# A change to a kernel

A Trainium2 kernel in raw Bass. Each change is traced through the code before it is run; then its result is given, and at the end why.

## The inputs

From the reference program:

~~~python
kernel_name = 'mk_decoder_postln_d4_seqx_r8_f991a1'
~~~

The reference program's inputs, by name, type and shape:

~~~text
x: float32 [4, 512, 128]
ctx_1024: float32 [4, 154, 128]
mask_BxSxS2_fk1: float32 [4, 512, 154]
L0_attn_Wq: float32 [128, 128]
L0_attn_bq: float32 [128]
L0_attn_Wk: float32 [128, 128]
L0_attn_bk: float32 [128]
L0_attn_Wv: float32 [128, 128]
L0_attn_bv: float32 [128]
L0_attn_dist_emb: float32 [255, 8]
L0_attn_Wo: float32 [128, 128]
L0_attn_bo: float32 [128]
L0_attn_ln_gamma: float32 [128]
L0_attn_ln_beta: float32 [128]
L0_xattn_w_q: float32 [16, 128, 64]
L0_xattn_w_k: float32 [16, 128, 64]
L0_xattn_w_v: float32 [16, 128, 64]
L0_xattn_w_o: float32 [16, 64, 128]
L0_ffn_w1: float32 [512, 128]
L0_ffn_conv_w: float32 [512, 1, 3]
L0_ffn_conv_b: float32 [512]
L0_ffn_w2: float32 [128, 512]
L1_attn_W_Q: float32 [512, 128]
L1_attn_W_K: float32 [512, 128]
L1_attn_W_V: float32 [512, 128]
L1_attn_W_g_w: float32 [512, 128]
L1_attn_W_g_b: float32 [512]
L1_attn_W_O: float32 [128, 512]
L1_attn_decay_log: float32 [8]
L1_xattn_Wq: float32 [128, 128]
L1_xattn_bq: float32 [128]
L1_xattn_Wk: float32 [128, 128]
L1_xattn_bk: float32 [128]
L1_xattn_Wv: float32 [128, 128]
L1_xattn_bv: float32 [128]
L1_ffn_router_w: float32 [8, 128]
L1_ffn_experts_bias: float32 [8]
L1_ffn_w1: float32 [8, 128, 256]
L1_ffn_w3: float32 [8, 128, 256]
L1_ffn_w2: float32 [8, 256, 128]
L1_ffn_sw1: float32 [1, 128, 256]
L1_ffn_sw3: float32 [1, 128, 256]
L1_ffn_sw2: float32 [1, 256, 128]
L2_attn_W_qkv: float32 [128, 384]
L2_attn_b_qkv: float32 [384]
L2_attn_W_out: float32 [128, 128]
L2_attn_b_out: float32 [128]
L2_xattn_Wq_c: float32 [128, 128]
L2_xattn_bq_c: float32 [128]
L2_xattn_Wk_s: float32 [128, 128]
L2_xattn_bk_s: float32 [128]
L2_xattn_Wv_s: float32 [128, 128]
L2_xattn_bv_s: float32 [128]
L2_xattn_Wq_s: float32 [128, 128]
L2_xattn_bq_s: float32 [128]
L2_xattn_Wk_c: float32 [128, 128]
L2_xattn_bk_c: float32 [128]
L2_xattn_Wv_c: float32 [128, 128]
L2_xattn_bv_c: float32 [128]
L2_xattn_Wg: float32 [128, 256]
L2_xattn_bg: float32 [128]
L2_ffn_Wg: float32 [128, 8]
L2_ffn_W1: float32 [8, 128, 256]
L2_ffn_W2: float32 [8, 256, 128]
L3_attn_Wqkv: float32 [128, 384]
L3_attn_Wo: float32 [128, 128]
L3_ffn_wg: float32 [32, 128]
L3_ffn_w1: float32 [32, 128, 128]
L3_ffn_w2: float32 [32, 128, 128]
L3_ffn_w3: float32 [32, 128, 128]
L3_ffn_sw1: float32 [128, 128]
L3_ffn_sw2: float32 [128, 128]
L3_ffn_sw3: float32 [128, 128]
~~~

## The kernel

This version passes the check below. Parts that the changes do not touch are left out, as marked.

~~~python
from contextlib import ExitStack, contextmanager
import concourse.bass as bass
from concourse import mybir
F32 = mybir.dt.float32
BF16 = mybir.dt.bfloat16
I32 = mybir.dt.int32
U16 = mybir.dt.uint16
ALU = mybir.AluOpType
ACT = mybir.ActivationFunctionType
AX = mybir.AxisListType
P = 128
BATCH = 4
SEQ = 512
DIM = 128
TILES = BATCH * SEQ // P
TPB = SEQ // P
MEM = 154
MH = MEM // 2
# ... lines 19 to 22 left out
    def __init__(self, eng, sem, done=0):
        self.eng, self.sem, self.done, self.n = eng, sem, done, 0
# ... lines 25 to 31 left out
    def sem(name):
        sems.append(nc.alloc_semaphore(name))
        return sems[-1]
# ... lines 35 to 37 left out
def add_and_norm(nc, k, name):
    with layer(nc) as sem, nc.Block() as block:
# ... lines 40 to 77 left out
        def _(pe):
            for b in range(BATCH):
                pe.wait_ge(x_ready, b + 1)
                for t in range(TPB):
                    mm = nc.tensor.transpose(k.ps[:, b, t * P:(t + 1) * P], k.x[:, b * TPB + t, :], k.ident[:])
# ... lines 83 to 184 left out
                                                         op0=ALU.mult, op1=ALU.add)
                ins.then_inc(y_added, 1)
            dve.sem_inc(y_added, 2)
            nc.vector.memset(k.y[:], 0.0).then_inc(y_cleared, 1)
            gate(0, 0)
            with dve.Fori(0, pairs) as j:
                for i in range(8):
                    gate(8 * j + i + 1, (i + 1) % 4)
                    add(8 * j + i, 2 * j + i // 4, i % 4)
            for i in range(4 * rest):
                if i + 1 < 4 * rest:
                    gate(8 * pairs + i + 1, (i + 1) % 4)
                add(8 * pairs + i, 2 * pairs + i // 4, i % 4)
def l0_attn(nc, k):
    H, HD, HG, NI = 16, 8, 8, 16
    RB = SEQ // NI
    LB = P // NI
    NB = RB // 4
    NG = H // HG
    REL = SEQ - NI + P
    SCALE = HD ** -0.5
    at = [0]
    def take(n):
        at[0] += n
        return k.scratch[:, at[0] - n:at[0]]
    w = take(4 * DIM)
    qrep, krep = (take(H * P).rearrange("p (h c) -> p h c", h=H) for _ in range(2))
    repb = take(2 * H)
    cols = take(3)
    rows = take(3 * DIM).rearrange("p (n d) -> p n d", n=3)
    diag = take(NI)
    rel_q, rel_k = take(1024), take(1024)
    rel_t = take(REL)
    qT, kT = take(BATCH * SEQ), take(BATCH * SEQ)
    vT = take(2 * SEQ).rearrange("p (n l) -> p n l", n=2)
    v9 = take(TILES * H * 9).rearrange("p (t h d) -> p t h d", t=TILES, h=H)
    v_b = take(TPB * H * 9).rearrange("p (t h d) -> p t h d", t=TPB, h=H)
    kexp = take(H * SEQ).rearrange("p (g n h i) -> p g n h i", g=NG, n=RB, h=HG)
    qexp = take(HG * P).rearrange("p (n i h) -> p n i h", n=LB, h=HG)
    qhead = take(HG * P).rearrange("p (n i h) -> p n i h", n=LB, h=HG)
    a_rows = take(4 * SEQ).rearrange("p (n r) -> p n r", n=4)
    score = take(H * SEQ).rearrange("p (g h r) -> p g h r", g=NG, h=HG)
    probs = take(HG * SEQ).rearrange("p (h r) -> p h r", h=HG)
# ... lines 228 to 233 stand in the diff
    with layer(nc) as sem, nc.Block() as block:
        proj_loaded = sem("l0a_proj_loaded")
        w_loaded = sem("l0a_w_loaded")
        ones_set = sem("l0a_ones_set")
        proj_ready = sem("l0a_proj_ready")
        proj_copied = sem("l0a_proj_copied")
        v_staged = sem("l0a_v_staged")
        v_turned = sem("l0a_v_turned")
        v_copied = sem("l0a_v_copied")
        kexp_ready = sem("l0a_kexp_ready")
        kexp_taken = sem("l0a_kexp_taken")
        qexp_ready = sem("l0a_qexp_ready")
        qexp_taken = sem("l0a_qexp_taken")
        qhead_ready = sem("l0a_qhead_ready")
        rel_ready = sem("l0a_rel_ready")
        a_ready = sem("l0a_a_ready")
        a_copied = sem("l0a_a_copied")
        a_moved = [sem(f"l0a_a_moved{n}") for n in range(4)]
        b_ready = sem("l0a_b_ready")
        b_added = sem("l0a_b_added")
        dve_step = sem("l0a_dve_step")
        max_ready = sem("l0a_max_ready")
        probs_ready = sem("l0a_probs_ready")
# ... lines 257 to 262 stand in the diff
        oT_copied = sem("l0a_oT_copied")
        y_ready = sem("l0a_y_ready")
        UNITS = NG * TPB
        TURN_AT = (3, 4, 6, 7, 8, 10, 12, 13)
        LAST = BATCH * UNITS
        SPREAD_K_AT = (2, 3, 4, 5, 6, 7, 11, 13)
        @block.sync
        def _(sp):
            for t, src in ((w, "l0a_w"), (cols, "l0a_cols")):
                sp.dma_start(t, k.a[src]).then_inc(proj_loaded, 16)
            for t, src in ((qrep, "l0a_qrep"), (krep, "l0a_krep"), (repb, "l0a_repb"),
                           (diag, "l0a_diag"), (rel_q[:, 0:1023], "l0a_rel_q"), (rel_k[:, 0:1023], "l0a_rel_k")):
                sp.dma_start(t, k.a[src]).then_inc(w_loaded, 16)
            sp.dma_start(rows, k.a["l0a_rows"].unsqueeze(0).to_broadcast([P, 3, DIM])).then_inc(w_loaded, 16)
            with sp.Fori(0, BATCH * TPB) as tile:
                for hg in range(NG):
                    for n in range(LB):
                        sp.wait_ge(a_copied, tile * (NG * LB) + hg * LB + n + 8)
                        if n == 0:
                            sp.wait_ge(probs_ready, tile * (NG * LB) + hg * LB + n + 8)
                        sp.dma_start(score[n * NI:(n + 1) * NI, hg, :, :], a_rows[:, n % 4, :]).then_inc(a_moved[n % 4], 16)
        @block.tensor
        def _(pe):
            pe.sem_inc(b_ready, 1)
            pe.sem_inc(probs_turned, HG)
            pe.sem_inc(heads_summed, HG)
            pe.wait_ge(ones_set, 1)
            def spread_q(tile, hg, it, half):
                pe.wait_ge(qexp_taken, it * 2 + half + 1)
                for h in range(4):
                    mm = nc.tensor.matmul(k.ps[:, 7, h * P:(h + 1) * P], qrep[:, hg * HG + half * 4 + h, :], k.xT[:, bass.ds(tile * P, P)], start=True, stop=True)
                mm.then_inc(qexp_ready, 1)
            def spread_k(b, hg, n, bank=7):
                if bank == 7:
                    pe.wait_ge(kexp_taken, b * H + (hg * HG + n + 1))
                nc.tensor.matmul(k.ps[:, bank, :], krep[:, hg * HG + n, :], k.xT[:, bass.ds(b * SEQ, SEQ)], start=True, stop=True).then_inc(kexp_ready, 1)
            def rows_of(b, t, it, base, n):
                pe.wait_ge(a_copied, base + n + 6)
                if n == 0:
                    pe.wait_ge(qexp_taken, it * 2 + 3)
                    pe.wait_ge(qhead_ready, it + 1)
                nc.tensor.matmul(k.ps[:, n % 2, :], qhead[:, n, :, :], kT[:, bass.ds(b * SEQ, SEQ)], start=True, stop=False)
                nc.tensor.matmul(k.ps[:, n % 2, :], qexp[:, n, :, :], rel_q[:, bass.ds(t * (-P) + (511 - n * NI), SEQ)], start=False, stop=True).then_inc(a_ready, 1)
            def last_term(tile, hg, base, g):
                pe.wait_ge(b_added, base + g + 1)
                if g == 0:
                    pe.wait_ge(rel_ready, tile + 1)
                for n in range(4):
                    r = 4 * g + n
                    mm = nc.tensor.matmul(k.ps[:, 2 + g % 2, n * P:(n + 1) * P], rel_t[:, (RB - 1 - r) * NI:(RB - 1 - r) * NI + P], kexp[:, hg, r, :, :], start=True, stop=True)
                mm.then_inc(b_ready, 1)
            def turn(base, h):
                pe.wait_ge(probs_ready, base + h + HG + 1)
                pe.wait_ge(turned_copied, base + h - 1)
                for r in range(TPB):
                    mm = nc.tensor.transpose(k.ps[:, 4 + h % 2, r * P:(r + 1) * P], probs[:, h, r * P:(r + 1) * P], k.ident[:])
                mm.then_inc(probs_turned, 1)
# ... lines 320 to 330 stand in the diff
                for s in range(16):
                    if s < 8:
                        rows_of(b, t, it, base, s)
                    else:
                        last_term(tile, hg, base, s - 8)
                    if following and s in (8, 9):
                        if k_of is not None and s == 8:
                            pe.wait_ge(kexp_taken, k_of[0] * H + (k_of[1] * HG + 7))
                        spread_q(tile + hg, 1 - hg, it + 1, s - 8)
                    if k_of is not None and s in SPREAD_K_AT:
                        if s == 11:
                            pe.wait_ge(qexp_taken, it * 2 + 5)
# ... lines 343 to 348 stand in the diff
                        sum_head(1 - hg, it, base, TURN_AT.index(s - 2))
                if k_of is not None:
                    pe.wait_ge(kexp_taken, k_of[0] * H + (k_of[1] * HG + HG + 1))
            pe.wait_ge(ones_set, 1)
            pe.wait_ge(proj_loaded, 32)
            for b in range(BATCH + 1):
                if b < BATCH:
                    for n in range(3):
                        mm = nc.tensor.matmul(k.ps[:, b % 2 * 4 + n, :], w[:, n * DIM:(n + 1) * DIM], k.xT[:, b * SEQ:(b + 1) * SEQ], start=True, stop=True)
                    mm.then_inc(proj_ready, 1)
                if b:
                    pe.wait_ge(proj_copied, b)
                    for t in range(TPB):
                        mm = nc.tensor.transpose(k.ps[:, (b - 1) % 2 * 4 + 3, t * P:(t + 1) * P], vT[:, (b - 1) % 2, t * P:(t + 1) * P], k.ident[:])
                    mm.then_inc(v_turned, 1)
            pe.wait_ge(v_copied, BATCH)
            pe.wait_ge(w_loaded, 112)
            for half in range(2):
                spread_q(0, 0, 0, half)
            pe.wait_ge(qexp_taken, 3)
            for n in range(HG):
                if n >= 4:
# ... lines 371 to 397 stand in the diff
                    mm = nc.tensor.transpose(k.ps[:, b, t * P:(t + 1) * P], o[:, b * TPB + t, :], k.ident[:])
                mm.then_inc(o_turned, 1)
            for b in range(BATCH):
                pe.wait_ge(oT_copied, b + 1)
                for t in range(TPB):
                    mm = nc.tensor.matmul(k.ps[:, 4 + b, t * P:(t + 1) * P], oT[:, (b * TPB + t) * P:(b * TPB + t + 1) * P], w[:, 3 * DIM:4 * DIM], start=True, stop=True)
                mm.then_inc(y_ready, 1)
        @block.gpsimd
        def _(pool):
            nc.gpsimd.memset(v9[:, :, :, 8:9], 1.0).then_inc(ones_set, 1)
            def mask_q(at, hg):
                nc.gpsimd.tensor_tensor(qhead, qT[:, bass.ds(at, P)].rearrange("p (n i) -> p n i", i=NI).unsqueeze(3).to_broadcast([P, LB, NI, HG]),
                                        k.headmask[:, hg * HG:(hg + 1) * HG].unsqueeze(1).unsqueeze(1).to_broadcast([P, LB, NI, HG]), ALU.mult).then_inc(qhead_ready, 1)
            def window(t):
                nc.gpsimd.tensor_tensor(rel_t, rel_k[:, bass.ds(t * P + NI - 1, REL)], k.ones[:, 0:1].to_broadcast([P, REL]), ALU.mult).then_inc(rel_ready, 1)
            def stage_v(tile):
                nc.gpsimd.tensor_tensor(v_b.rearrange("p t h d -> p (t h d)"), v9[:, bass.ds(tile, TPB), :, :].rearrange("p t h d -> p (t h d)"), k.ones[:, 0:1].to_broadcast([P, TPB * H * 9]), ALU.mult).then_inc(v_staged, 1)
            def first_of_tile(tile):
                pool.wait_ge(a_ready, tile * (NG * LB) + LB)
                mask_q(tile * P, 1)
            def second_of_tile(tile, next_t):
                pool.wait_ge(a_ready, tile * (NG * LB) + 2 * LB)
                mask_q(tile * P + P, 0)
                pool.wait_ge(b_ready, tile * (NG * HG) + 2 * HG + 1)
                window(next_t)
            pool.wait_ge(proj_copied, BATCH)
            mask_q(0, 0)
            pool.wait_ge(w_loaded, 112)
            window(0)
            pool.wait_ge(v_copied, BATCH)
            stage_v(0)
            first_of_tile(0)
            with pool.Fori(0, BATCH - 1) as b:
                with pool.Fori(0, TPB - 1) as t:
                    second_of_tile(b * TPB + t, t + 1)
                    first_of_tile(b * TPB + t + 1)
                end = (b + 1) * TPB
                second_of_tile(end - 1, 0)
                first_of_tile(end)
                pool.wait_ge(heads_summed, end * (NG * HG) + HG)
                stage_v(end)
            with pool.Fori(0, TPB - 1) as t:
                second_of_tile(t + (BATCH - 1) * TPB, t + 1)
                first_of_tile(t + ((BATCH - 1) * TPB + 1))
        @block.scalar
        def _(act):
# ... lines 444 to 446 left out
            def copy_rows(base, b32, n, before):
                act.wait_ge(a_ready, base + n + 1)
                if n < 4 and before:
                    act.wait_ge(a_moved[n], b32)
                if n >= 4:
                    act.wait_ge(a_moved[n % 4], b32 + 16)
                nc.scalar.copy(a_rows[:, n % 4, :], k.ps[:, n % 2, :]).then_inc(a_copied, 1)
            def exp_head(hg, it, base, h):
                if h % 4 == 0:
                    act.wait_ge(max_ready, it * 2 + h // 4 - 1)
                act.wait_ge(probs_turned, base + h - HG + 1)
                nc.scalar.activation(probs[:, h, :], score[:, hg, h, :], ACT.Exp, bias=top[:, hg, h:h + 1], scale=SCALE).then_inc(probs_ready, 1)
            def unit(tile, hg, scores=True, before=True):
                it = tile * NG + hg
                base, b32 = it * HG, it * 32
                exps_first = (0, 0, 2, 5, 8, 8, 8, 8)
                h = 0
                for n in range(LB):
                    while before and h < exps_first[n]:
                        exp_head(1 - hg, it, base, h)
                        h += 1
                    if scores:
                        copy_rows(base, b32, n, before)
            for b in range(BATCH):
                act.wait_ge(proj_ready, b + 1)
                if b >= 2:
                    act.wait_ge(v_turned, b - 1)
                for n, t in enumerate((qT[:, b * SEQ:(b + 1) * SEQ], kT[:, b * SEQ:(b + 1) * SEQ], vT[:, b % 2, :])):
                    ins = nc.scalar.activation(t, k.ps[:, b % 2 * 4 + n, :], ACT.Identity, bias=cols[:, n:n + 1])
                ins.then_inc(proj_copied, 1)
                act.wait_ge(v_turned, b + 1)
                nc.scalar.copy(v9[:, b * TPB:(b + 1) * TPB, :, 0:8], k.ps[:, b % 2 * 4 + 3, :].rearrange("p (t h d) -> p t h d", t=TPB, h=H)).then_inc(v_copied, 1)
            unit(0, 0, before=False)
            with act.Fori(0, TILES - 1) as tile:
                unit(tile, 1)
                unit(tile + 1, 0)
            unit(TILES - 1, 1)
            unit(TILES, 0, scores=False)
            for b in range(BATCH):
                act.wait_ge(o_turned, b + 1)
                nc.scalar.copy(oT[:, b * SEQ:(b + 1) * SEQ], k.ps[:, b, :]).then_inc(oT_copied, 1)
        @block.vector
        def _(dve):
            dve.sem_inc(kexp_taken, 1)
# ... lines 491 to 496 stand in the diff
                dve.wait_ge(qexp_ready, it * 2 + half + 1)
                for h in range(4 * half, 4 * half + 4):
                    ins = nc.vector.scalar_tensor_tensor(out=qexp[:, :, :, h], in0=k.ps[:, 7, (h % 4) * P:(h % 4 + 1) * P].rearrange("p (n i) -> p n i", i=NI),
                                                         scalar=repb[:, hg * HG + h:hg * HG + h + 1], in1=diag.unsqueeze(1).to_broadcast([P, LB, NI]), op0=ALU.add, op1=ALU.mult)
                ins.then_inc(qexp_taken, 1)
            def add_last(hg, it, base, g):
                dve.wait_ge(b_ready, base + g + 2)
                if g == 0:
                    for n in range(4):
                        dve.wait_ge(a_moved[n], it * 32 + 32)
                part = score[:, hg, :, g * 4 * NI:(g + 1) * 4 * NI].rearrange("p h (n j) -> p n h j", n=4)
                nc.vector.tensor_tensor(part, k.ps[:, 2 + g % 2, :].rearrange("p (n h j) -> p n h j", n=4, h=HG), part, ALU.add).then_inc(b_added, 1)
            def find_max(hg, it, base):
                dve.wait_ge(b_added, base + HG + 2)
                for half in range(2):
                    part = top[:, hg, half * 4:half * 4 + 4]
                    nc.vector.tensor_reduce(part, score[:, hg, half * 4:half * 4 + 4, :], AX.X, ALU.max, negate=True).then_inc(dve_step, 1)
                    dve.wait_ge(dve_step, it * 2 + half + 1)
                    nc.vector.tensor_scalar(part, part, SCALE, None, ALU.mult).then_inc(max_ready, 1)
            def copy_turned(base, h):
# ... lines 517 to 533 stand in the diff
                for s in range(16):
                    if following and s in (8, 9):
                        take_q(1 - hg, it + 1, s - 8)
                    if k_of is not None and s in SPREAD_K_AT:
                        take_k(*k_of, SPREAD_K_AT.index(s))
                    if s >= 9:
# ... lines 540 to 568 stand in the diff
    with layer(nc) as sem, nc.Block() as block:
        dve_step = sem("l0n_dve_step")
        squared = sem("l0n_squared")
        centred = sem("l0n_centred")
        var_ready = sem("l0n_var_ready")
        rstd_ready = sem("l0n_rstd_ready")
        sq = k.scratch[:, SCRATCH - TILES * DIM:SCRATCH].rearrange("p (t d) -> p t d", t=TILES)
        stat, y3 = k.ln_stat, k.y
        def row(n):
            return rows[:, n:n + 1, :].to_broadcast([P, TILES, DIM])
        def col(n):
            return stat[:, n, :].unsqueeze(2).to_broadcast([P, TILES, DIM])
        @block.vector
        def _(dve):
            step = Chain(dve, dve_step)
            step(nc.vector.tensor_tensor(y3[:], y3[:], row(0), ALU.add))
            step(nc.vector.tensor_tensor(y3[:], y3[:], k.x[:], ALU.add))
            step(nc.vector.tensor_reduce(stat[:, 0, :], y3[:], AX.X, ALU.add))
            step(nc.vector.tensor_scalar(stat[:, 0, :], stat[:, 0, :], 1.0 / DIM, None, ALU.mult))
            nc.vector.tensor_tensor(y3[:], y3[:], col(0), ALU.subtract).then_inc(centred, 1)
            dve.wait_ge(squared, 1)
            step(nc.vector.tensor_reduce(stat[:, 1, :], sq, AX.X, ALU.add))
            nc.vector.tensor_scalar(stat[:, 1, :], stat[:, 1, :], 1.0 / DIM, 1e-12, ALU.mult, ALU.add).then_inc(var_ready, 1)
            dve.wait_ge(rstd_ready, 1)
            step(nc.vector.tensor_tensor(y3[:], y3[:], col(2), ALU.mult))
            step(nc.vector.tensor_tensor(y3[:], y3[:], row(1), ALU.mult))
            step(nc.vector.tensor_tensor(y3[:], y3[:], row(2), ALU.add))
        @block.scalar
        def _(act):
            act.wait_ge(centred, 1)
            nc.scalar.activation(sq, y3[:], ACT.Square).then_inc(squared, 1)
        @block.gpsimd
        def _(pool):
            pool.wait_ge(var_ready, 1)
            nc.gpsimd.tensor_tensor(stat[:, 2, :], stat[:, 1, :], k.minus_half[:], ALU.pow).then_inc(rstd_ready, 1)
def l0_xattn(nc, k):
    H, HD, U = 16, 64, 4
    UNITS = H // U
    PAIRS = H // 2
    NEG = 1e8
    at = [0]
    def take(n):
        at[0] += n
        return k.scratch[:, at[0] - n:at[0]]
# ... lines 613 to 697 left out
    NB = 4
    at[0] = left
# ... lines 700 to 702 left out
    probsT = take(NB * U * 2 * P)[:MH].rearrange("p (n c l) -> p n c l", n=NB, c=2 * U)
# ... lines 704 to 706 left out
    with layer(nc) as sem, nc.Block() as block:
# ... lines 708 to 714 left out
        rinv_ready = sem("l0x_rinv_ready")
# ... lines 716 to 727 left out
        def _(pe):
# ... lines 729 to 737 left out
            def turn(base, u):
# ... lines 739 to 741 left out
                for c in range(2 * U):
                    mm = nc.tensor.transpose(k.ps[:MH, 4 + c // 4, (c % 4) * P:(c % 4 + 1) * P], probs[:, g, c // 2, (c % 2) * MH:(c % 2 + 1) * MH], k.ident[:])
                mm.then_inc(probs_turned, 1)
            def sum_heads(b, it, base, t, g):
# ... lines 746 to 748 left out
                for c in range(2 * U):
                    mm = nc.tensor.matmul(y_bank(t), probsT[:, g, c, :], values[:, bass.ds(b * 2 + c % 2, 1), U * g + c // 2, :],
# ... lines 751 to 772 left out
        def _(pool):
            pool.sem_inc(y_taken, 2)
            pool.sem_inc(probs_ready, NB)
            with pool.Fori(0, TILES) as it:
                for u in range(UNITS):
                    pool.wait_ge(rinv_ready, it * UNITS + u + 1)
                    nc.gpsimd.tensor_tensor(probs[:, u], probs[:, u], rsum[:, u].unsqueeze(2).to_broadcast([P, U, MEM]), ALU.mult).then_inc(probs_ready, 1)
        @block.scalar
        def _(act):
# ... lines 782 to 789 left out
            def copy_turned(base, u):
# ... lines 791 to 793 left out
                nc.scalar.copy(probsT[:, g].rearrange("p (n c) l -> p n (c l)", n=2), k.ps[:MH, 4:6, :]).then_inc(turned_copied, 1)
# ... lines 795 to 819 left out
        def _(dve):
# ... lines 821 to 833 left out
            def invert(base, u):
                dve.wait_ge(exp_ready, base + u)
                g = (u - 1) % NB
                nc.vector.reciprocal(rsum[:, g], rsum[:, g]).then_inc(rinv_ready, 1)
# ... lines 838 to 846 left out
def l0_ffn(nc, k):
# ... lines 848 to 850 left out
    at = [0]
    def take(n, dt=F32):
        at[0] += n
        s = k.scratch[:, at[0] - n:at[0]]
        return s if dt == F32 else s.bitcast(dt)
# ... lines 856 to 872 left out
    with layer(nc) as sem, nc.Block() as block:
# ... lines 874 to 890 left out
        def _(act):
            nc.scalar.copy(identb, k.ident[:]).then_inc(ident_ready, 1)
# ... lines 893 to 913 left out
    with layer(nc) as sem, nc.Block() as block:
# ... lines 915 to 930 left out
        def _(pe):
            with pe.Fori(0, BATCH) as b:
                pe.wait_ge(x_quantised, b + 1)
                pe.wait_ge(y_taken, b * TPB + TPB)
                for t in range(TPB):
                    mm = nc.tensor.transpose(k.ps[:, 6 + t // 2, 2 * P + t % 2 * P:3 * P + t % 2 * P], xq[:, t, :], k.ident[:])
# ... lines 937 to 1014 left out
def l1_attn(nc, k):
    H, HD, W = 8, 64, 512
    PAIRS = H // 2
    EPS = 1e-6
    at = [0]
    def take(n):
        at[0] += n
        return k.scratch[:, at[0] - n:at[0]]
# ... lines 1023 to 1038 left out
    with layer(nc) as sem, nc.Block() as block:
# ... lines 1040 to 1059 left out
        def _(dve):
            nc.vector.memset(start[:, P:SEQ], 0.0)
            nc.vector.tensor_copy(start[:, 0:P], k.ident[:]).then_inc(p_step, 1)
# ... lines 1063 to 1066 left out
    with layer(nc) as sem, nc.Block() as block:
# ... lines 1068 to 1088 left out
        def _(pe):
            with pe.Fori(0, BATCH) as b:
# ... lines 1091 to 1123 left out
                for t in range(TPB):
                    for c in range(PAIRS):
                        mm = nc.tensor.transpose(k.ps[:, t, c * P:(c + 1) * P], o[:, t, c * P:(c + 1) * P], k.ident[:])
# ... lines 1127 to 1153 left out
        def _(dve):
            dve.sem_inc(head_taken, 2)
            with dve.Fori(0, BATCH) as b:
# ... lines 1157 to 1165 left out
                for h in range(H + 1):
# ... lines 1167 to 1172 left out
                    if h >= 1:
                        g = h - 1
                        sums = k.ps[:, 4 + g % 2, 0:TPB * (HD + 1)].rearrange("p (t d) -> p t d", t=TPB)
                        dve.wait_ge(heads_summed, b * H + g + 1)
                        step(nc.vector.tensor_scalar(rinv[:, g % 2, :].unsqueeze(2), sums[:, :, HD:HD + 1], EPS, 2.0, ALU.add, ALU.mult))
                        step(nc.vector.reciprocal(rinv[:, g % 2, :], rinv[:, g % 2, :]))
                        nc.vector.tensor_tensor(o[:, :, g * HD:(g + 1) * HD], sums[:, :, 0:HD], rinv[:, g % 2, :].unsqueeze(2).to_broadcast([P, TPB, HD]), ALU.mult).then_inc(head_taken, 1)
# ... lines 1180 to 1182 left out
def l1_xattn(nc, k):
    H, HD, U = 16, 8, 4
    UNITS = H // U
    NB = 4
    with layer(nc) as sem, nc.Block() as block:
# ... lines 1188 to 1203 left out
        at = [0]
        def take(n):
            at[0] += n
            return k.scratch[:, at[0] - n:at[0]]
# ... lines 1208 to 1216 left out
        probsT = take(NB * U * 2 * P)[:MH].rearrange("p (n c l) -> p n c l", n=NB, c=2 * U)
# ... lines 1218 to 1230 left out
        def _(pe):
# ... lines 1232 to 1252 left out
            def turn(base, u):
# ... lines 1254 to 1256 left out
                for c in range(2 * U):
                    mm = nc.tensor.transpose(k.ps[:MH, 4 + c // 4, (c % 4) * P:(c % 4 + 1) * P], probs[:, g, c // 2, (c % 2) * MH:(c % 2 + 1) * MH], k.ident[:])
                mm.then_inc(probs_turned, 1)
            def sum_heads(b, it, base, half, g):
# ... lines 1261 to 1263 left out
                for c in range(2 * U):
                    h = U * g + c // 2
                    mm = nc.tensor.matmul(k.ps[:, 6 + half, h * 9:h * 9 + 9], probsT[:, g, c, :], v9[:, bass.ds(b, 1), c % 2, h, :], start=(c % 2 == 0), stop=(c % 2 == 1))
# ... lines 1267 to 1321 left out
        def _(dve):
# ... lines 1323 to 1331 left out
            def copy_turned(base, u):
# ... lines 1333 to 1335 left out
                nc.vector.tensor_copy(probsT[:, g].rearrange("p (n c) l -> p n (c l)", n=2), k.ps[:MH, 4:6, :]).then_inc(turned_copied, 1)
# ... lines 1337 to 1339 left out
            def divide(it, base, half):
                dve.wait_ge(heads_summed, base + NB)
                sums = k.ps[:, 6 + half, 0:H * 9].rearrange("p (h d) -> p h d", h=H)
                nc.vector.reciprocal(rinv.unsqueeze(2), sums[:, :, 8:9]).then_inc(r_step, 1)
                dve.wait_ge(r_step, it)
                nc.vector.tensor_tensor(k.y[:, bass.ds(it - 1, 1), :].rearrange("p o (h d) -> p (o h) d", h=H), sums[:, :, 0:8], rinv.unsqueeze(2).to_broadcast([P, H, 8]), ALU.mult).then_inc(o_taken, 1)
            def tile(it, half, first=False):
# ... lines 1347 to 1351 left out
                if not first:
                    divide(it, base, 1 - half)
# ... lines 1354 to 1360 left out
            divide(TILES, TILES * UNITS, 1)
# ... lines 1362 to 1414 left out
def l2_attn(nc, k):
    H, HD, WIN, N = 16, 8, 32, 16
    G = N // 4
    NEG = -1e30
    at = [0]
    def take(n):
        at[0] += n
        return k.scratch[:, at[0] - n:at[0]]
# ... lines 1423 to 1438 left out
    with layer(nc) as sem, nc.Block() as block:
# ... lines 1440 to 1444 left out
        v_copied = sem("l2a_v_copied")
# ... lines 1446 to 1453 left out
        o_ready = sem("l2a_o_ready")
# ... lines 1455 to 1469 left out
        def _(pe):
# ... lines 1471 to 1481 left out
            def finish(b, score_next, project_next):
# ... lines 1483 to 1486 left out
                for n in range(N):
                    mm = nc.tensor.transpose(k.ps[:, 4 + n // 4, (n % 4) * P:(n % 4 + 1) * P], attn[:, n, :], k.ident[:])
# ... lines 1489 to 1498 left out
                mm.then_inc(o_ready, 1)
# ... lines 1500 to 1510 left out
            pe.wait_ge(v_copied, 1)
# ... lines 1512 to 1529 left out
        def _(act):
# ... lines 1531 to 1539 left out
            def finish(b, score_next, project_next):
# ... lines 1541 to 1547 left out
                act.wait_ge(o_ready, b + 1)
# ... lines 1549 to 1553 left out
            nc.scalar.activation(vT.rearrange("p (b l) -> p b l", b=BATCH)[:, :, 0:VW], k.ps[:, 0:BATCH, 0:VW], ACT.Identity, bias=vb[:, 0:1]).then_inc(v_copied, 1)
# ... lines 1555 to 1602 left out
def l2_xattn(nc, k):
    SCALE = DIM ** -0.5
    at = [0]
    def take(n):
        at[0] += n
        return k.scratch[:, at[0] - n:at[0]]
# ... lines 1609 to 1658 left out
    with layer(nc) as sem, nc.Block() as block:
# ... lines 1660 to 1663 left out
        v_copied = sem("l2x_v_copied")
# ... lines 1665 to 1687 left out
        def _(pe):
            with pe.Fori(0, BATCH) as b:
# ... lines 1690 to 1703 left out
                for a in range(2):
                    for t in range(TPB):
                        mm = nc.tensor.transpose(k.ps[:MH, a, t * P:(t + 1) * P], p1[:, t, a * MH:(a + 1) * MH], k.ident[:])
                mm.then_inc(p1_turned, 1)
                pe.wait_ge(p2_ready, b + 1)
                for r in range(TPB):
                    for a in range(2):
                        mm = nc.tensor.transpose(k.ps[:, 3 + r // 2, (r % 2) * MEM + a * MH:(r % 2) * MEM + (a + 1) * MH], p2[:, a, r * P:(r + 1) * P], k.ident[:MH, :MH])
# ... lines 1712 to 1720 left out
                pe.wait_ge(v_copied, b + 1)
# ... lines 1722 to 1766 left out
        def _(dve):
            with dve.Fori(0, BATCH) as b:
                step = Chain(dve, dve_step, b * 10)
                dve.wait_ge(v_ready, b + 1)
                nc.vector.tensor_tensor(vc, tiles(k.ps[:, 2, :]), rows[:, 1:2, :].to_broadcast([P, TPB, DIM]), ALU.add).then_inc(v_copied, 1)
# ... lines 1772 to 1797 left out
def l2_ffn(nc, k):
# ... lines 1799 to 1808 left out
    with layer(nc) as sem, nc.Block() as block:
# ... lines 1810 to 1819 left out
        prob, cmp, tie, sel, base, tmp, oh = (buf(i) for i in range(7))
# ... lines 1821 to 1833 left out
        def _(pe):
# ... lines 1835 to 1844 left out
            nc.tensor.matmul(k.ps[:, 2, 0:n], k.before[:], tie, start=True, stop=True)
# ... lines 1846 to 1909 left out
def l3_attn(nc, k):
    H, HD, NS = 16, 8, 4
    at = [0]
    def take(n):
        at[0] += n
        return k.scratch[:, at[0] - n:at[0]]
# ... lines 1916 to 1934 left out
    v_b = kT.rearrange("p (t h d) -> p t h d", t=TPB, h=H)
    probsT = qT.rearrange("p (n r) -> p n r", n=NS)
# ... lines 1937 to 1941 left out
    with layer(nc) as sem, nc.Block() as block:
# ... lines 1943 to 1949 left out
        v_copied = sem("l3a_v_copied")
# ... lines 1951 to 1962 left out
        def _(pe):
            pe.wait_ge(w_loaded, 48)
            for b in range(BATCH):
# ... lines 1966 to 1976 left out
                if b >= 2:
                    pe.wait_ge(v_copied, b - 1)
                for t in range(TPB):
                    mm = nc.tensor.transpose(k.ps[:, 6 + b % 2, t * P:(t + 1) * P], vT[:, b % 2, t * P:(t + 1) * P], k.ident[:])
# ... lines 1981 to 1986 left out
        def _(act):
            act.wait_ge(ones_set, 1)
            for b in range(BATCH):
# ... lines 1990 to 1992 left out
                nc.scalar.copy(v9[:, b * TPB:(b + 1) * TPB, :, 0:8], k.ps[:, 6 + b % 2, :].rearrange("p (t h d) -> p t h d", t=TPB, h=H)).then_inc(v_copied, 1)
# ... lines 1994 to 2046 left out
    with layer(nc) as sem, nc.Block() as block:
# ... lines 2048 to 2056 left out
        rinv_ready = sem("l3a_rinv_ready")
        sums_copied = sem("l3a_sums_copied")
        sums_turned = sem("l3a_sums_turned")
# ... lines 2060 to 2063 left out
        HH = H // 2
        @block.tensor
        def _(pe):
# ... lines 2067 to 2075 left out
            def turn(u0, u, h):
                pe.wait_ge(probs_ready, u0 + (u + NS + 1))
                pe.wait_ge(copied[h % 2], u0 + (u + 1))
                for r in range(TPB):
                    mm = nc.tensor.transpose(k.ps[:, 4 + h % 2, r * P:(r + 1) * P], probs[:, h % NS, r * P:(r + 1) * P], k.ident[:])
                mm.then_inc(probs_turned, 1)
            def sum_head(it, u0, u, h):
# ... lines 2083 to 2086 left out
                for r in range(TPB):
                    mm = nc.tensor.matmul(k.ps[at:at + V, 6 + h // HH, n * P:(n + 1) * P], v_b[:, r, h, :], probsT[:, h % NS, r * P:(r + 1) * P], start=(r == 0), stop=(r == TPB - 1))
                mm.then_inc(heads_summed, 1)
            def turn_sums(done, half):
                pe.wait_ge(sums_copied, done + 1)
                for n in range(2):
                    mm = nc.tensor.transpose(k.ps[:, 6 + half, (2 + n) * P:(3 + n) * P], o_rows[:, half, n * P:(n + 1) * P], k.ident[:])
                mm.then_inc(sums_turned, 1)
            def tile(b, it, first):
                u0 = it * H
                for i in range(H):
# ... lines 2098 to 2101 left out
                    if i == 6 and not first:
                        turn_sums(it * 2 - 1, 1)
                    if i == HH + 6:
                        turn_sums(it * 2, 0)
                    score(b, it, u0, i, first)
            with pe.Fori(0, BATCH) as b:
# ... lines 2108 to 2116 left out
                turn_sums(end * 2 - 1, 1)
            pe.wait_ge(o_taken, 2 * TILES + 1)
            for b in range(BATCH):
                for t in range(TPB):
                    mm = nc.tensor.transpose(k.ps[:, b, t * P:(t + 1) * P], o[:, b * TPB + t, :], k.ident[:])
# ... lines 2122 to 2128 left out
        def _(pool):
            def stage_v(at):
                nc.gpsimd.tensor_tensor(v_b[:, :, :, 0:9].rearrange("p t h d -> p (t h) d"), v9[:, bass.ds(at, TPB), :, :].rearrange("p t h d -> p (t h) d"), k.ones[:, 0:1].unsqueeze(2).to_broadcast([P, TPB * H, 9]), ALU.mult).then_inc(v_staged, 1)
# ... lines 2132 to 2136 left out
            nc.gpsimd.memset(v_b, 0.0).then_inc(v_cleared, 1)
# ... lines 2138 to 2153 left out
        def _(act):
# ... lines 2155 to 2160 left out
            def copy_turned(it, u, h):
                act.wait_ge(probs_turned, it * H + (u + NS + 1))
                act.wait_ge(heads_summed, it * H + (u + 1))
                nc.scalar.copy(probsT[:, h % NS, :], k.ps[:, 4 + h % 2, :]).then_inc(copied[1], 2)
# ... lines 2165 to 2178 left out
        def _(dve):
# ... lines 2180 to 2184 left out
            def copy_turned(it, u, h):
                dve.wait_ge(probs_turned, it * H + (u + NS + 1))
                dve.wait_ge(heads_summed, it * H + (u + 1))
                nc.vector.tensor_copy(probsT[:, h % NS, :], k.ps[:, 4 + h % 2, :]).then_inc(copied[0], 2)
            def copy_sums(it, u, half):
                dve.wait_ge(heads_summed, it * H + (u + NS + 1))
                nc.vector.tensor_copy(o_rows[:, half, :], k.ps[:, 6 + half, 0:2 * P]).then_inc(sums_copied, 1)
            def divide(at, done, half):
                dve.wait_ge(sums_turned, done + 1)
                sums = k.ps[:, 6 + half, 2 * P:4 * P].rearrange("p (h d) -> p h d", h=HH)
                nc.vector.reciprocal(rinv[:, half, 0:HH].unsqueeze(2), sums[:, :, 8:9]).then_inc(rinv_ready, 1)
                dve.wait_ge(rinv_ready, done + 1)
                nc.vector.tensor_tensor(o[:, bass.ds(at, 1), half * 64:(half + 1) * 64].rearrange("p o (h d) -> p (o h) d", h=HH), sums[:, :, 0:8], rinv[:, half, 0:HH].unsqueeze(2).to_broadcast([P, HH, 8]), ALU.mult).then_inc(o_taken, 1)
            def tile(it, first):
                for i in range(H):
# ... lines 2200 to 2202 left out
                    if not first and i == 4:
                        copy_sums(it, -1, 1)
                    if not first and i == 6:
                        divide(it - 1, it * 2 - 1, 1)
                    if i == HH + 4:
                        copy_sums(it, HH - 1, 0)
                    if i == HH + 6:
                        divide(it, it * 2, 0)
            with dve.Fori(0, BATCH) as b:
# ... lines 2212 to 2216 left out
                copy_sums(end, -1, 1)
                divide(end - 1, end * 2 - 1, 1)
# ... lines 2219 to 2263 left out
def l3_ffn(nc, k):
# ... lines 2265 to 2271 left out
    with layer(nc) as sem, nc.Block() as block:
# ... lines 2273 to 2280 left out
        score, group, gtop, keepg, goh, gtmp, masked, oh, tmp, sel, top, base = (
            buf(0), buf(1, TILES * G), buf(2, TILES), buf(3, TILES * G), buf(4, TILES * G), buf(5, TILES * G),
            buf(6), buf(7), buf(8), buf(9), buf(10, TILES), buf(11))
# ... lines 2284 to 2288 left out
        def _(pe):
# ... lines 2290 to 2294 left out
            nc.tensor.matmul(k.ps[:, 1, :], k.before[:], sel, start=True, stop=True)
# ... lines 2296 to 2344 left out
def decoder(nc, a, out, first=0, last=12):
    ctx = ExitStack()
    with ctx:
# ... lines 2348 to 2352 left out
        k.ctx = ctx.enter_context(nc.sbuf_tensor("ctx_rows", [P, BATCH, 2, DIM], F32))
        k.ctxT = ctx.enter_context(nc.sbuf_tensor("ctx_turned", [P, BATCH * MEM], F32))
        k.ident = ctx.enter_context(nc.sbuf_tensor("ident", [P, P], F32))
# ... lines 2356 to 2360 left out
        k.before = ctx.enter_context(nc.sbuf_tensor("before", [P, P], F32))
# ... lines 2362 to 2364 left out
        k.ps = ctx.enter_context(nc.psum_tensor("banks", [P, 8, 512], F32))
# ... lines 2366 to 2377 left out
def prologue(nc, k, ctx):
    a = k.a
    with layer(nc) as sem, nc.Block() as block:
# ... lines 2381 to 2390 left out
        def _(pool):
# ... lines 2392 to 2395 left out
            nc.gpsimd.affine_select(out=k.before[:], in_=k.ones[:], compare_op=ALU.is_gt, fill=0.0, base=0,
                                    pattern=[[1, P]], channel_multiplier=-1)
            nc.gpsimd.affine_select(out=k.ident[:], in_=k.ones[:], compare_op=ALU.is_equal, fill=0.0, base=0,
                                    pattern=[[-1, P]], channel_multiplier=1).then_inc(ident_ready, 1)
        @block.tensor
        def _(pe):
            pe.wait_ge(ident_ready, 1)
            pe.wait_ge(loaded, 48)
            for b in range(BATCH):
                for t in range(TPB):
                    mm = nc.tensor.transpose(k.ps[:, b, t * P:(t + 1) * P], k.x[:, b * TPB + t, :], k.ident[:])
                mm.then_inc(turned, 1)
            for b in range(BATCH):
                for h in range(2):
                    mm = nc.tensor.transpose(k.ps[:, 4 + b // 2, (b % 2) * MEM + h * MH:(b % 2) * MEM + (h + 1) * MH], k.ctx[:MH, b, h, :], k.ident[:MH, :MH])
# ... lines 2411 to 2512 left out
~~~

## The check

Each version is built for the chip and then run in the instruction-level simulator with its race detector on. The run must end, and the outputs must be finite and agree with the reference within bounds. A version can fail by a data race, a semaphore race, a deadlock, NaN or inf, wrong values, a read of memory that it has not written, or a refusal by the build. The simulator fills memory that was never written with NaN and refuses most reads of bytes that still belong to an earlier tile.

## Change 1, to the kernel above

~~~diff
--- before.py
+++ after.py
@@ -228,6 +228,7 @@
     probsT = take(2 * SEQ).rearrange("p (n r) -> p n r", n=2)
     top = take(H).rearrange("p (g h) -> p g h", g=NG)
     rinv = take(HG)
+    sum_rows = take(2 * P)
     assert at[0] <= SCRATCH, at[0]
     o = k.y
     oT = kexp.rearrange("p g n h i -> p (g n h i)")[:, 0:TILES * DIM]
@@ -257,6 +258,9 @@
         probs_turned = sem("l0a_probs_turned")
         turned_copied = sem("l0a_turned_copied")
         heads_summed = sem("l0a_heads_summed")
+        sums_cleared = sem("l0a_sums_cleared")
+        sums_copied = sem("l0a_sums_copied")
+        sums_turned = sem("l0a_sums_turned")
         rinv_ready = sem("l0a_rinv_ready")
         o_ready = sem("l0a_o_ready")
         o_turned = sem("l0a_o_turned")
@@ -320,11 +324,18 @@
             def sum_head(hg, it, base, h):
                 pe.wait_ge(turned_copied, base + h + 1)
                 if h == 0:
-                    pe.wait_ge(o_ready, it)
+                    pe.wait_ge(sums_copied, it)
+                at, n = 32 * (h % 4), h // 4
                 for r in range(TPB):
-                    mm = nc.tensor.matmul(k.ps[:, 6, h * 9:h * 9 + 9], probsT[:, h % 2, r * P:(r + 1) * P], v_b[:, r, hg * HG + h, :], start=(r == 0), stop=(r == TPB - 1))
+                    mm = nc.tensor.matmul(k.ps[at:at + 9, 6, n * P:(n + 1) * P], v_b[:, r, hg * HG + h, :], probsT[:, h % 2, r * P:(r + 1) * P], start=(r == 0), stop=(r == TPB - 1))
                 mm.then_inc(heads_summed, 1)
-            def unit(b, t, hg, before=True, following=True, k_of=None, v_first=False):
+            def turn_sums(it):
+                pe.wait_ge(sums_copied, it)
+                pe.wait_ge(o_ready, it - 1)
+                for n in range(2):
+                    mm = nc.tensor.transpose(k.ps[:, 6, (2 + n) * P:(3 + n) * P], sum_rows[:, n * P:(n + 1) * P], k.ident[:])
+                mm.then_inc(sums_turned, 1)
+            def unit(b, t, hg, before=True, two_before=True, following=True, k_of=None, v_first=False):
                 tile = b * TPB + t
                 it = tile * NG + hg
                 base = it * HG
@@ -343,6 +354,8 @@
                         spread_k(*k_of, SPREAD_K_AT.index(s))
                     if before and s in TURN_AT:
                         turn(base, TURN_AT.index(s))
+                    if two_before and s == TURN_AT[1]:
+                        turn_sums(it)
                     if before and s - 2 in TURN_AT:
                         if s == TURN_AT[0] + 2 and v_first:
                             pe.wait_ge(v_staged, b + 1)
@@ -371,27 +384,30 @@
                     pe.wait_ge(kexp_taken, n - 2)
                 spread_k(0, 0, n, bank=n % 4)
             pe.wait_ge(kexp_taken, HG + 1)
-            unit(0, 0, 0, before=False, k_of=(0, 1))
+            pe.wait_ge(sums_cleared, 1)
+            unit(0, 0, 0, before=False, two_before=False, k_of=(0, 1))
+            unit(0, 0, 1, two_before=False, v_first=True)
             with pe.Fori(0, BATCH - 1) as b:
-                unit(b, 0, 1, v_first=True)
-                unit(b, 1, 0)
                 with pe.Fori(1, TPB - 1) as t:
-                    unit(b, t, 1)
-                    unit(b, t + 1, 0)
+                    for hg in range(NG):
+                        unit(b, t, hg)
+                unit(b, TPB - 1, 0)
                 unit(b, TPB - 1, 1, k_of=(b + 1, 0))
                 unit(b + 1, 0, 0, k_of=(b + 1, 1))
+                unit(b + 1, 0, 1, v_first=True)
             b = BATCH - 1
-            unit(b, 0, 1, v_first=True)
-            unit(b, 1, 0)
             with pe.Fori(1, TPB - 1) as t:
-                unit(b, t, 1)
-                unit(b, t + 1, 0)
+                for hg in range(NG):
+                    unit(b, t, hg)
+            unit(b, TPB - 1, 0)
             unit(b, TPB - 1, 1, following=False)
+            turn_sums(LAST)
             for h in range(HG):
                 turn(LAST * HG, h)
                 if h:
                     sum_head(1, LAST, LAST * HG, h - 1)
             sum_head(1, LAST, LAST * HG, HG - 1)
+            turn_sums(LAST + 1)
             pe.wait_ge(o_ready, LAST + 1)
             for b in range(BATCH):
                 for t in range(TPB):
@@ -491,6 +507,7 @@
             dve.sem_inc(qexp_taken, 1)
             dve.sem_inc(b_added, 2)
             dve.sem_inc(turned_copied, HG)
+            dve.sem_inc(sums_copied, 1)
             dve.sem_inc(o_ready, 1)
             dve.wait_ge(w_loaded, 112)
             def take_q(hg, it, half):
@@ -517,17 +534,20 @@
                 dve.wait_ge(probs_turned, base + h + 1)
                 dve.wait_ge(heads_summed, base + h - 1)
                 nc.vector.tensor_copy(probsT[:, h % 2, :], k.ps[:, 4 + h % 2, :]).then_inc(turned_copied, 1)
-            def divide(tile, hg, it, base):
+            def copy_sums(base):
                 dve.wait_ge(heads_summed, base + HG)
-                sums = k.ps[:, 6, 0:HG * 9].rearrange("p (h d) -> p h d", h=HG)
+                nc.vector.tensor_copy(sum_rows, k.ps[:, 6, 0:2 * P]).then_inc(sums_copied, 1)
+            def divide(tile, hg, it):
+                dve.wait_ge(sums_turned, it - 1)
+                sums = k.ps[:, 6, 2 * P:4 * P].rearrange("p (h d) -> p h d", h=HG)
                 nc.vector.reciprocal(rinv.unsqueeze(2), sums[:, :, 8:9]).then_inc(rinv_ready, 1)
-                dve.wait_ge(rinv_ready, it)
+                dve.wait_ge(rinv_ready, it - 1)
                 nc.vector.tensor_tensor(o[:, bass.ds(tile, 1), hg * 64:(hg + 1) * 64].rearrange("p o (h d) -> p (o h) d", h=HG), sums[:, :, 0:8], rinv.unsqueeze(2).to_broadcast([P, HG, 8]), ALU.mult).then_inc(o_ready, 1)
             def take_k(b, hg, n, bank=7):
                 dve.wait_ge(kexp_ready, b * H + (hg * HG + n + 1))
                 nc.vector.scalar_tensor_tensor(out=kexp[:, hg, :, n, :], in0=k.ps[:, bank, :].rearrange("p (n i) -> p n i", i=NI),
                                                scalar=repb[:, H + hg * HG + n:H + hg * HG + n + 1], in1=diag.unsqueeze(1).to_broadcast([P, RB, NI]), op0=ALU.add, op1=ALU.mult).then_inc(kexp_taken, 1)
-            def unit(b, t, hg, before=True, following=True, k_of=None):
+            def unit(b, t, hg, before=True, two_before=True, following=True, k_of=None):
                 tile = b * TPB + t
                 it = tile * NG + hg
                 base = it * HG
@@ -540,29 +560,39 @@
                         add_last(hg, it, base, s - 9)
                     if before and s in TURN_AT:
                         copy_turned(base, TURN_AT.index(s))
+                    if two_before and s == TURN_AT[1]:
+                        divide(tile - 1, hg, it)
                 add_last(hg, it, base, 7)
                 find_max(hg, it, base)
                 if before:
-                    divide(tile - 1 + hg, 1 - hg, it, base)
+                    copy_sums(base)
             for half in range(2):
                 take_q(0, 0, half)
             for n in range(HG):
                 take_k(0, 0, n, bank=n % 4)
-            unit(0, 0, 0, before=False, k_of=(0, 1))
+            dve.wait_ge(v_copied, BATCH)
+            nc.vector.memset(k.ps[:, 6, 0:2 * P], 0.0).then_inc(sums_cleared, 1)
+            unit(0, 0, 0, before=False, two_before=False, k_of=(0, 1))
+            unit(0, 0, 1, two_before=False)
             with dve.Fori(0, BATCH - 1) as b:
-                with dve.Fori(0, TPB - 1) as t:
-                    unit(b, t, 1)
-                    unit(b, t + 1, 0)
+                with dve.Fori(1, TPB - 1) as t:
+                    for hg in range(NG):
+                        unit(b, t, hg)
+                unit(b, TPB - 1, 0)
                 unit(b, TPB - 1, 1, k_of=(b + 1, 0))
                 unit(b + 1, 0, 0, k_of=(b + 1, 1))
+                unit(b + 1, 0, 1)
             b = BATCH - 1
-            with dve.Fori(0, TPB - 1) as t:
-                unit(b, t, 1)
-                unit(b, t + 1, 0)
+            with dve.Fori(1, TPB - 1) as t:
+                for hg in range(NG):
+                    unit(b, t, hg)
+            unit(b, TPB - 1, 0)
             unit(b, TPB - 1, 1, following=False)
+            divide(TILES - 1, 0, LAST)
             for h in range(HG):
                 copy_turned(LAST * HG, h)
-            divide(TILES - 1, 1, LAST, LAST * HG)
+            copy_sums(LAST * HG)
+            divide(TILES - 1, 1, LAST + 1)
             for b in range(BATCH):
                 dve.wait_ge(y_ready, b + 1)
                 nc.vector.tensor_copy(k.y[:, b * TPB:(b + 1) * TPB, :], k.ps[:, 4 + b, :].rearrange("p (t d) -> p t d", t=TPB))
~~~

### Trace

1. Hunks in order.
 - `sum_rows = take(2 * P)`: 256 more floats of scratch.
 - Three semaphores: `sums_cleared`, `sums_copied`, `sums_turned`.
 - PE `sum_head`: output turns from `ps[:, 6, h*9..]` into `ps[at:at+9, 6, n*P..]`, operands swapped; its wait goes from `o_ready` to `sums_copied`.
 - PE `turn_sums`: `sum_rows` into bank 6, columns 256:512.
 - PE `unit`: `turn_sums(it)` at s=4. PE loops regrouped, tail extended.
 - DVE: `sums_copied` seeded with 1; `copy_sums`; `divide` reads bank 6 columns 256:512 and moves to s=4 of the next unit but one; a bank 6 memset; loops regrouped.

2. Space. The printed takes come to 41339 floats before and 41595 after. `SCRATCH` is on a left-out line and guarded by an assert, so no total against the limit can be formed. Growth is 1 KiB.

3. Is the new matmul legal and right? `lhsT` is `v_b[:, r, head, :]`, [128, 9]; `rhs` is `probsT`, [128, 128]; the output is [9, 128] at partition 0, 32, 64 or 96. `l3_attn` has an output `k.ps[at:at + V, ...]` of the same style, and the Trainium skill (TensorE) names those four starts as column tiles. For h=5, at=32, n=1. The transpose of n=1 puts partition 32+d in column 256+128+32+d = 256+32*5+d, which is what `rearrange("p (h d) -> p h d", h=HG)` with width 32 reads. Values and the row sum at d=8 land correctly.

4. Do partitions 9..31 of each quadrant hold anything bad? `copy_sums` reads all 128 partitions. `nc.vector.memset(k.ps[:, 6, 0:2 * P], 0.0)` writes them and PE passes `pe.wait_ge(sums_cleared, 1)` before any `sum_head`. The matmuls name nine partitions, so the others stay zero. Before the memset, bank 6 was last read by ACT for batch 3; `dve.wait_ge(v_copied, BATCH)` covers that, since that copy is later on ACT's queue. Initialised.

5. Accumulation bits. Each `sum_head` issues its four matmuls r=0..3 without another instruction between. `turn_sums` stands at s=4, between groups. h and h+4 share a quadrant, but the first group is closed when the second starts, and only bits are cleared. No partial sum is lost.

6. Counts. `sums_copied` starts at 1, and `copy_sums` runs in units 1..31 and in the tail. Unit 1: `sum_head` needs 1, met. Unit 2: `turn_sums(2)` needs `sums_copied`>=2 (unit 1's copy) and `o_ready`>=1 (seed). `divide` in unit 2 needs `sums_turned`>=1 and `rinv_ready`>=1. Unit 3: `o_ready`>=2, from unit 2's divide. Tail: `turn_sums(32)` needs `sums_copied` 32 (1+31) and `o_ready` 31 (1+30); `divide(.., LAST)` needs `sums_turned` 31 (30+1). `turn_sums(33)` needs 33 and 32, supplied by the final copy and that divide. Final `o_ready` is 33 = LAST+1. All exact.

7. Loops. For b=0: units (0,0,0), (0,0,1), then t=1,2 both halves, (3,0), (3,1), then (b+1,0,0), (b+1,0,1). PE and DVE take the same order; it runs 0..31. `v_first` goes to (b,0,1) and waits `v_staged` b+1, as before. `divide(tile - 1, hg, it)` names the unit two back: unit 2 is (1,0), so tile 0, hg 0. Correct.

8. Deadlock? At s=4 PE does `turn(base, 1)` and then `turn_sums`, whose waits belong to the preceding DVE unit. DVE at s=4 does `copy_turned` 1, then `divide`. Nothing on PE up to s=4 waits for this divide, so no cycle appears. `sum_rows` is rewritten only after `heads_summed` base+8, from matmuls issued later on PE than the transposes that read it.

9. What orders bank 6 now that `pe.wait_ge(o_ready, it)` has left `sum_head`? Previously no sum matmul could start before the DVE divide was over. Take unit 2, base=16. PE at s=4: `turn_sums(2)` writes bank 6, columns 256:512. PE at s=5: `rows_of`, then `sum_head(.., h=0)` writes bank 6, partitions 0:9, columns 0:128. Its waits are `turned_copied` >= 17 and `sums_copied` >= 2. With the seed of 8 and unit 1's eight copies, 17 is the copy of h=0, made by DVE at s=3. 2 is the copy at the end of unit 1. Neither comes after `divide`.

10. On DVE, `divide` in unit 2 stands after the s=4 copy. It reads `sums[:, :, 8:9]` and then `sums[:, :, 0:8]`, all 128 partitions of bank 6, with only `dve.wait_ge(sums_turned, it - 1)` in front. PE's s=5 `sum_head` therefore is unordered with both reads. At s=6, h=1 needs `turned_copied` 18, the s=4 copy, which also precedes the divide: unordered again, in quadrant 1. At s=8, h=2 needs 19, the s=6 copy behind the divide's issue.

11. Do disjoint columns save it? The bytes differ: 0:128 against 256:512. The Trainium skill (PSUM) says a TensorE write and a VectorE read in the same bank and quadrant collide even at disjoint columns, with an error and wrong read data, and that guarding goes by bank and quadrant. Quadrant 0 is in both accesses. Could the `rows_of` matmuls at s=5 separate them in time? They lie between, but their wait `a_copied` base+11 comes from ACT and depends on no divide; that is a distance in time, not an order.

12. Other bank 6 pairs. `copy_sums` against the next `sum_head` or `turn_sums`: both wait `sums_copied`. `turn_sums` against the previous divide: `o_ready, it - 1`. Tail: `sum_head(1, LAST, ..)` waits on a copy that DVE issues after `divide(.., LAST)`; that copy also needs `probs_turned` from the tail's turns. Output projection into bank 6 follows `o_ready` LAST+1. Only the pair of steps 9 and 10 is open.

13. Weighing. Values, counts, initialisation and loop order hold. One fault remains, from unit 2 on: in unit 2 PE's sums for heads 0 and 1 go into bank 6 while DVE's divide may be reading the same bank and quadrants, after the `o_ready` wait was dropped. The forecast is a PSUM bank conflict reported as a race; the doubt is that the byte ranges are disjoint and the matmuls between may keep them apart in time.

Verdict before the run: it fails with a data race (chance of passing: 36 in 100).

### Result

The version failed with a data race.

~~~text
PsumBankConflict: PSUM bank conflict (core 0): DVE READ(banks) and the earlier PE WRITE(banks) both use PSUM bank 6, partitions 0-31, and nothing orders them: the earlier instruction is PE instruction #278 and engine DVE is only synchronized with PE instructions through #272.
Prior Instruction I-681 :  PE Matmult out=[dt.float32@banks_set+3072:[[4096, 9], [1, 128]]] in=[dt.float32@scratch_set+40675:[[42000, 128], [1, 128]], dt.float32@scratch_set+15643:[[42000, 128], [1, 9]]] start_tensor_calc=False stop_tensor_calc=True tile_size=(128, 32) tile_position=(0, 0)  update:S[l0a_heads_summed]++1
Current Instruction I-3726 : DVE Reciprocal wait:S[l0a_sums_turned]>=R[DVE_tmp_3723] out=[dt.float32@scratch_set+41331:[[42000, 128], [1, 8]]] in=[dt.float32@banks_set+3336:[[4096, 128], [32, 8]]]  update:S[l0a_rinv_ready]++1
~~~

## Trying a fix

Steps 9 and 10 found it. PE #278 is head 0's fourth sum, after two `rows_of` matmuls; #272 ends `turn_sums`. DVE's Reciprocal reads bank 6 from column 264. Dropping `pe.wait_ge(o_ready, it)` opened this; restoring it before head 0 holds all later heads too.

~~~diff
--- before.py
+++ after.py
@@ -326,4 +326,5 @@
                 if h == 0:
                     pe.wait_ge(sums_copied, it)
+                    pe.wait_ge(o_ready, it)
                 at, n = 32 * (h % 4), h // 4
                 for r in range(TPB):
~~~

With its seed, `o_ready` stands at 1 in unit 1, reaches 2 at unit 2's divide and 32 at `divide(TILES - 1, 0, LAST)`, so `it` is exact everywhere. That divide needs only the transposes of s=4, issued before the new wait at s=5, so no cycle arises. Scratch is unchanged. What remains is a fault the early stop hid, in later units or the tail; the recounted semaphores make that unlikely. Chance of passing: 90 in 100.

The patched version passed the check.

The run confirms that restoring the wait in `sum_head` closes the fault with no second fault behind it; the patched version was not run on a chip. It cures the fault. It gives up the overlap of the divide with head 0's and head 1's sums, and with the PE instructions that stand behind the wait on PE's queue, such as `rows_of` and `turn` of s=6. The forecast's "needs only the transposes of s=4" is too narrow. In a unit the copies of heads 0 and 1 stand before the divide on VectorE's queue and need the turns of s=3 and s=4. The tail's divide needs `turn_sums(LAST)`, outside any s=4. PE issues all of these before the new wait, so they close no cycle with it.

## Why change 1 failed

The deciding rule stands in the message and in the Trainium skill (PSUM): two engines in one bank and quadrant conflict even at disjoint columns. In the original kernel `pe.wait_ge(o_ready, it)` gave the order.

A chip would be exposed too: the skill states that overlapping accesses raise `PSUM_COLLISION` and give wrong reads. Whether they overlap in time there is not run.

The trace in hindsight. Steps 9 and 10 decided it and hold. Step 11 applied the bank and quadrant rule; the result settles step 13's doubt about disjoint columns and the `rows_of` matmuls between, since neither orders the pair for the checker.

The counts recheck: 41339 and 41595 floats, `o_ready` 31 before the tail's divide, 33 at the end. Step 2 left the space open because `SCRATCH` is not printed; the message's row stride of 42000 leaves room for 41595.

Step 10's second pair, head 1 at s=6, is not named by the message. The patched version orders both pairs: head 0's sum waits for the divide, and head 1's comes later on PE's queue.

To carry over. When a change drops or moves a wait between two of TensorE, ScalarE and VectorE, or places new data in a PSUM bank that two of them use, check the order of their accesses by bank and 32-partition quadrant, not by columns. Reads count as well as writes.
